# A change to a kernel

A Trainium2 kernel in raw Bass. Each change is traced through the code before it is run; then its result is given, and at the end why.

## The inputs

From the reference program:

~~~python
kernel_name = 'mk_gnn_preln_d4_gnn_r32_810ac8'
~~~

The reference program's inputs, by name, type and shape:

~~~text
x: float32 [3125, 64]
src: int32 [103125]
dst: int32 [103125]
edge_attr_64: float32 [103125, 64]
edge_attr_8: float32 [103125, 8]
edge_weight: float32 [103125]
L0_gnn_W: float32 [64, 64]
L0_gnn_a: float32 [1, 128]
L0_gnn_ln_gamma: float32 [64]
L0_gnn_ln_beta: float32 [64]
L1_gnn_Wk1: float32 [64, 64]
L1_gnn_Wk2: float32 [64, 64]
L1_gnn_Wk3: float32 [64, 576]
L1_gnn_Wv1: float32 [64, 64]
L1_gnn_Wv2: float32 [64, 64]
L1_gnn_Wv3: float32 [64, 576]
L1_gnn_W_logit: float32 [128, 4]
L1_gnn_W_out: float32 [576, 64]
L2_gnn_W: float32 [64, 64]
L2_gnn_a_src: float32 [64]
L2_gnn_a_dst: float32 [64]
L2_gnn_b: float32 [64]
L3_gnn_attn_w: float32 [128]
~~~

## The kernel

This version passes the check below. Parts that the changes do not touch are left out, as marked.

~~~python
from contextlib import ExitStack, contextmanager
import concourse.bass as bass
from concourse import mybir
P = 128
N, D, E = 3125, 64, 103125
NB = -(-N // P)
NP = NB * P
W = 808
K = 4
T = W // K
TW = K * P
S = 8
# ... lines 13 to 15 left out
G1 = GN - P
KE = GE // P
WD = 20
WN = -(-N // WD)
BW = NB * WD
SL = 360
WIDE = 16
assert GN + WN - 1 <= SL and SL % 8 == 0
COLS = 512
NJ = -(-N // COLS)
CROW = 3126
CSIZE = NP * N
FAR = 1.0e9
BIG = 1.0e30
EPS = 1e-5
HEADS = ((0, 10), (10, 28), (28, 46), (46, 64))
ORDER = (0, 2, 1, 3)
# ... lines 33 to 39 stand in the diff
    def __init__(self, eng, sem):
        self.eng, self.sem, self.n, self.var = eng, sem, 0, None
    def ran(self, ins):
        ins.then_inc(self.sem, 1)
        self.n += 1
    def settle(self):
        if self.var is None:
            if self.n:
                self.eng.wait_ge(self.sem, self.n)
        else:
            self.eng.wait_ge(self.sem, self.var + self.n)
    def do(self, ins):
        self.ran(ins)
        self.settle()
    @contextmanager
    def loop(self, trips, steps):
        n = self.n
# ... lines 57 to 61 left out
def build(nc, x_in, src_in, dst_in, dst_before, dst_after, ea64, ea8, ew, w0, a0, gam, bet, wk1, wk2, wk3, wv1, wv2, wv3,
          wlog, wout, w2, a2s, a2d, b2, aw3, const, out):
# ... lines 64 to 76 left out
    hs_dump = nc.dram_tensor("hs_dump", (T, D, TW), F32).ap()
    run_rows = nc.dram_tensor("run_rows", (P * W, D), F32).ap()
    run_v = run_rows.rearrange("(p c) f -> p (c f)", p=P)
    with ExitStack() as ctx:
        def sb(name, shape, dt=F32):
            return ctx.enter_context(nc.sbuf_tensor(name, shape, dt))
        def sem(name):
            return ctx.enter_context(nc.semaphore(name))
        cst = sb("cst", [P, C_ALL])
        ident = cst[:, C_ID:C_ID + P]
        nid = cst[:, C_NID:C_NID + NB]
# ... lines 88 to 136 left out
        cb.at = NP
# ... lines 138 to 141 left out
        walkc = cb(C_END - C_ALL)
        iota, group_c = walkc[:, 0:COLS], walkc[:, COLS:COLS + 6]
        iota20, minus = cb(COLS), cb(P)
# ... lines 145 to 152 left out
        iota16 = cb(COLS, F16)
# ... lines 154 to 156 left out
        cb.at = NP
        fbuf = [cb(4 * BW).rearrange("p (s f) -> p s f", s=4) for _ in range(2)]
        assert cb.at <= NP + 4 * 2 * GE
        cb.at = NP
# ... lines 161 to 169 left out
        ht = big_m[0:D, :]
        ctile4 = [*ctile, m_row[:, 0:N], spare]
        unused = big_m.bitcast(BF16)[:, 0:N]
        stile4 = [*stile, spare, m_row[:, 0:N]]
        mask4 = [*mask, *(v.bitcast(BF16)[:, 0:N] for v in ptile)]
        ot = arena[0:D + 1, NP + 2 * N:NP + 2 * N + NP]
        mx = [sb(f"mx{i}", [P, 4]) for i in range(4)]
        slope_score = sb("slope_score", [P, NB])
        lw = [sb(f"lw{i}", [P, D + 1]) for i in range(2)]
        mxt = sb("mxt", [P, NB])
        tmp_n = sb("tmp_n", [P, NB, D])
        agg = sb("agg", [P, NB, D + 1])
        diag0, frow = (agg[:, :, :].rearrange("p b f -> p (b f)")[:, i * P:(i + 1) * P] for i in range(2))
        junk_w = tmp_n[:, :, :].rearrange("p b f -> p (b f)")[:, 0:W]
        c1 = Carve()
        logit = c1(W * 4).rearrange("p (c h) -> p c h", h=4)
        w1, wb = c1(P), c1(P)
# ... lines 187 to 193 stand in the diff
            c.at = stage_at
            return c
        cs = stage()
        raw, square = cs(W * S), cs(W * S)
        parts = [[cs(W * S, BF16) for _ in range(3)], [cs(W * S, BF16) for _ in range(2)]]
        parts[1].append(square[:, 0:W * S // 2].bitcast(BF16))
        cw = stage()
        wk3n, wv3n = cw(9 * D), cw(9 * D)
# ... lines 202 to 208 stand in the diff
        prod = [cw(TW) for _ in range(2)]
        xs = [cw(K * D) for _ in range(2)]
        xd = [cw(K * D) for _ in range(2)]
        first = [cw(K * D) for _ in range(2)]
        u = [cw(K * D) for _ in range(2)]
        gidx = [sb(f"gidx{i}", [P, K], I32) for i in range(2)]
        cm = stage()
        wedge, gate, last_of = cm(W), cm(W), cm(W)
        scan = cm(W)
        fwd = [cm(W) for _ in range(4)]
        seg = cm(4 * W).rearrange("p (c h) -> p c h", h=4)
        c3 = stage()
        xs2 = [c3(K * D) for _ in range(2)]
        hv = [c3(TW) for _ in range(2)]
        xa = [c3(K * D) for _ in range(2)]
        x0 = [c3(K * D) for _ in range(2)]
        xat = [c3(TW) for _ in range(2)]
        x0t = [c3(TW // 2) for _ in range(2)]
        sht2 = [c3(TW, BF16) for _ in range(2)]
        dt_ = [c3(TW) for _ in range(2)]
        vt = [*(c3(TW) for _ in range(4)), c3(TW // 2)]
        msgt = c3(TW // 2)
        run = [c3(K * D) for _ in range(2)]
# ... lines 232 to 239 left out
        banks = ctx.enter_context(nc.psum_tensor("banks", [P, 8 * COLS], F32))
        ps = [banks[:, i * COLS:(i + 1) * COLS] for i in range(8)]
# ... lines 242 to 244 left out
        loaded, wloaded, consts = sem("loaded"), sem("wloaded"), sem("consts")
# ... lines 246 to 268 left out
        sp_go = sem("sp_go")
        masked, maxed = sem("masked"), sem("maxed")
        arg_ready, exp_ready, p_ready, pv_done = (
            sem("arg_ready"), sem("exp_ready"), sem("p_ready"), sem("pv_done"))
        mt_ps, mt_sb, diag_sb, mrow_ps, mrow_sb = (
            sem("mt_ps"), sem("mt_sb"), sem("diag_sb"), sem("mrow_ps"), sem("mrow_sb"))
        ot_sb, agg_ps = sem("ot_sb"), sem("agg_ps")
        act_q, act_a = sem("act_q"), sem("act_a")
        table_out = sem("table_out")
        ea_in = [sem(f"ea_in{i}") for i in range(2)]
        gathered = [sem(f"gathered{i}") for i in range(2)]
        xs_out = [sem(f"xs_out{i}") for i in range(2)]
        hs_out = [sem(f"hs_out{i}") for i in range(2)]
        u_ready, ut_ps, ut_sb = sem("u_ready"), sem("ut_ps"), sem("ut_sb")
        idx_ready = sem("idx_ready")
        sht_in = [sem(f"sht_in{i}") for i in range(2)]
        h1_ps, h1_sb, h2k_ps, h2v_ps, h2k_sb, h2v_sb = (
# ... lines 286 to 291 stand in the diff
        tile_in = [sem(f"tile_in{i}") for i in range(2)]
        hidden_in = [sem(f"hidden_in{i}") for i in range(2)]
        xa_sb, xa_ps, xat_sb = sem("xa_sb"), sem("xa_ps"), sem("xat_sb")
        tv_ps, y_ps, dt_sb, vt_sb, msg_ps, msg_sb, msgx_ps, run_sb = (
            sem("tv_ps"), sem("y_ps"), sem("dt_sb"), sem("vt_sb"), sem("msg_ps"), sem("msg_sb"),
            sem("msgx_ps"), sem("run_sb"))
        half_ps = sem("half_ps")
        run_out = [sem(f"run_out{i}") for i in range(2)]
        carry_out, sums_in = sem("carry_out"), sem("sums_in")
        mrow_ready = sem("mrow_ready")
        x_ready, x_out = sem("x_ready"), sem("x_out")
        def barrier(eng, k):
            eng.drain().then_inc(phase, 1)
            eng.wait_ge(phase, 5 * k)
        def at(sem_, value, eng):
            if not (isinstance(value, int) and value <= 0):
                eng.wait_ge(sem_, value)
# ... lines 309 to 311 left out
        def each(first, last, body):
            for b in range(first, last):
                body(b, b % 4, b // 4, b // 2)
        @block.sync
        def _(sp):
            sp.dma_start(walkc, const[:, C_ALL:C_END]).then_inc(walk_in, 16)
# ... lines 318 to 325 left out
            sp.dma_start(cst[:, :], const[:, 0:C_ALL]).then_inc(consts, 16)
# ... lines 327 to 333 left out
            sp.dma_start(wtmp[:, 0, :], w0).then_inc(wloaded, 16)
            sp.dma_start(wtmp[:, 1, :], w2).then_inc(wloaded, 16)
            with nc.allow_non_contiguous_dma(reason="columns of 64 numbers"):
                for k in range(2):
                    sp.dma_start(vtmp[:, 0, k:k + 1], a0[0, k * D:(k + 1) * D].rearrange("(d o) -> d o", o=1)).then_inc(wloaded, 16)
                sp.dma_start(vtmp[:, 1, 0:1], a2s.rearrange("(d o) -> d o", o=1)).then_inc(wloaded, 16)
                sp.dma_start(vtmp[:, 1, 1:2], a2d.rearrange("(d o) -> d o", o=1)).then_inc(wloaded, 16)
                for k in range(2):
                    sp.dma_start(main[:, 2, D + k:D + k + 1], aw3[k * D:(k + 1) * D].rearrange("(d o) -> d o", o=1)).then_inc(wloaded, 16)
            for dest, row in ((gamb, gam), (betb, bet), (b2b, b2)):
                sp.dma_start(dest[:, :], row.rearrange("(o d) -> o d", o=1).to_broadcast([P, D])).then_inc(wloaded, 16)
            sp.wait_ge(setup_d, 2)
            sp.dma_start(h_table[NP:HROWS, :], zeros[:, 0:D]).then_inc(table_out, 16)
            def flush(q, par):
# ... lines 348 to 350 left out
                sp.dma_start(slots_v[:, bass.ds(q * 4, 4), :], fbuf[par]).then_inc(flushed[par], 16)
# ... lines 352 to 363 left out
            def load_pass(rows, tiles, arrived, used, base):
                n = len(tiles)
                def one(b, r, quarter=None, half=None):
# ... lines 367 to 370 left out
                    sp.dma_start(tiles[r % n], rows[bass.ds(b, 1), :, :].rearrange("o p f -> (o p) f")).then_inc(arrived[r % n], 16)
# ... lines 372 to 374 left out
            def load4(b, r):
                sp.dma_start(ctile4[r % 4], c_rows[bass.ds(b, 1), :, :].rearrange("o p f -> (o p) f")).then_inc(c4_in[r % 4], 16)
            def store_mask(b, r):
# ... lines 378 to 380 left out
                sp.dma_start(mask_rows[bass.ds(b, 1), :, :].rearrange("o p f -> (o p) f"), mask[r % 2]).then_inc(mask_out[r % 2], 16)
# ... lines 382 to 395 left out
                sp.wait_ge(mask_out[par], 16 * (13 - par))
            barrier(sp, 2)
            sp.dma_start(raw, ea8).then_inc(split_in, 16)
            sp.wait_ge(h_ready, 2)
            sp.dma_start(h_table[0:NP, :].rearrange("(b p) f -> p b f", p=P), h[:, :, :]).then_inc(table_out, 16)
            for v in range(2):
                for k in range(3):
                    sp.wait_ge(split_sb, 3 * v + k + 1)
                    sp.dma_start(sh_rows[v, k * S:(k + 1) * S, :].rearrange("s (g n) -> (s g) n", g=P // S), parts[v][k]).then_inc(split_out, 16)
            sp.wait_ge(table_out, 32)
            sp.wait_ge(split_out, 16 * 6)
            barrier(sp, 3)
            sp.wait_ge(setup_p, 1)
            for k in range(2):
                r = slice(k * D, (k + 1) * D)
                sp.dma_start(w1[r, 0:D], wk1).then_inc(wloaded, 16)
                sp.dma_start(w1[r, D:P], wv1).then_inc(wloaded, 16)
# ... lines 413 to 420 stand in the diff
            wout_v = wout[D:D * 9, :].rearrange("(d s) o -> s d o", s=S)
            for s_ in range(S):
                half = s_ % 2
                sp.dma_start(wo[s_ // 2][half * D:(half + 1) * D, :], wout_v[s_]).then_inc(wloaded, 16)
            def p1_load(t, par):
                sp.dma_start(eat[par], ea64[bass.ds(t, 1), :, :].rearrange("o p f -> (o p) f")).then_inc(ea_in[par], 16)
            def p1_first(t, par):
                sp.dma_start(first[par], placed_v[:, bass.ds(t * (K * D), K * D)]).then_inc(first_in[par], 16)
            def p1_components(t, par):
                for k in range(2):
                    sp.dma_start(sht[par][D * k:D * k + 3 * S, :], sh_rows[0, :, bass.ds(t * TW, TW)]).then_inc(sht_in[par], 16)
            def p1_rows(t, par, n):
                sp.wait_ge(gathered[par], n)
                sp.dma_start(xs_dump[:, bass.ds(t * (K * D), K * D)], xs[par]).then_inc(xs_out[par], 16)
            def p1_value(t, par):
                sp.wait_ge(h2v_sb, t + 1)
                sp.dma_start(hs_dump[bass.ds(t, 1), :, :].rearrange("o d n -> (o d) n"), h2v[par][0:D, :]).then_inc(hs_out[par], 16)
            full = K * 16
# ... lines 439 to 454 left out
            for t in range(T):
                p1_turn(t, t % 2, (t // 2 + 1) * full, t + 2 < T)
            p1_value(T - 1, 1)
            for par in range(2):
                sp.wait_ge(xs_out[par], 16 * (T // 2))
                sp.wait_ge(hs_out[par], 16 * (T // 2))
# ... lines 461 to 464 left out
            def p2_rows(t, par):
                sp.dma_start(xs2[par], xs_dump[:, bass.ds(t * (K * D), K * D)]).then_inc(tile_in[par], 16)
            def p2_hidden(t, par):
                for k in range(2):
                    sp.dma_start(hv[par][k * D:(k + 1) * D, :], hs_dump[bass.ds(t, 1), :, :].rearrange("o p f -> (o p) f")).then_inc(hidden_in[par], 16)
                    sp.dma_start(sht2[par][D * k:D * k + 3 * S, :], sh_rows[1, :, bass.ds(t * TW, TW)]).then_inc(hidden_in[par], 16)
            def p2_store(t, par):
                sp.wait_ge(run_sb, t + 1)
                sp.dma_start(run_v[:, bass.ds(t * (K * D), K * D)], run[par]).then_inc(run_out[par], 16)
# ... lines 474 to 488 left out
            for i in range((T - 6) // 2):
                for r in range(2):
                    p2_turn(i * 2 + (4 + r), r)
            p2_turn(T - 2, 0)
            p2_turn(T - 1, 1, rows=False)
            for t in range(T - 3, T):
                p2_store(t, t % 2)
            for par in range(2):
                sp.wait_ge(run_out[par], 16 * (T // 2))
# ... lines 498 to 508 left out
        def _(pool):
# ... lines 510 to 513 left out
            for i in range(-(-WN // WIDE)):
                if i >= 2:
                    pool.wait_ge(relaid_sb, 2 * i - 2)
                for w in range(i * WIDE, min(i * WIDE + WIDE, WN)):
                    pool.indirect_dma_start(out=win[i % 2][:, (w % WIDE) * BW:(w % WIDE + 1) * BW], out_offset=None, in_=slots,
                                            in_offset=bass.IndirectOffsetOnAxis(ap=slot_i[:, w:w + 1], axis=0)).then_inc(win_in[i % 2], 16)
                if i == 1:
                    pool.wait_ge(rows_ready, 1)
                for b in range(3 * i - 3, min(3 * i, NB)) if i else ():
                    if b >= 3:
                        pool.wait_ge(row_counted, b - 2)
                    pool.indirect_dma_start(out=found[b % 3], out_offset=None, in_=dst_in,
                                            in_offset=bass.IndirectOffsetOnAxis(ap=row_i[:, b:b + 1], axis=0)).then_inc(row_found[b % 3], 16)
            barrier(pool, 1)
            barrier(pool, 2)
            for b in range(NB):
                pool.indirect_dma_start(out=placed, out_offset=bass.IndirectOffsetOnAxis(ap=start_i[:, b:b + 1], axis=0),
# ... lines 531 to 533 left out
            pool.indirect_dma_start(out=seed[:, :], out_offset=None, in_=h_table,
                                    in_offset=bass.IndirectOffsetOnAxis(ap=dsti[:, 0:1], axis=0)).then_inc(seed_in, 16)
            for v in (wb, wl, k3[4], wo[4], wo[5], sht[0], sht[1]):
                z = pool.memset(v, 0.0)
            z.then_inc(setup_p, 1)
            def p1_gather(t, par, n):
# ... lines 540 to 545 left out
                for k in range(K):
                    pool.indirect_dma_start(out=xs[par][:, k * D:(k + 1) * D], out_offset=None, in_=h_table,
                                            in_offset=bass.IndirectOffsetOnAxis(ap=gidx[par][:, k:k + 1], axis=0)).then_inc(gathered[par], 16)
            p1_gather(0, 0, None)
            p1_gather(1, 1, None)
            for i in range((T - 2) // 2):
# ... lines 552 to 558 left out
            def p2_xa(t, par, n):
# ... lines 560 to 563 left out
                ac = logit[:, bass.ds(t * K, K), :]
                o = xa[par].rearrange("p (c f) -> p c f", c=K)
                i0 = xs2[par].rearrange("p (c f) -> p c f", c=K)
                for hd, (lo, hi) in enumerate(HEADS):
                    pool.tensor_tensor(o[:, :, lo:hi], i0[:, :, lo:hi], ac[:, :, hd:hd + 1].to_broadcast([P, K, hi - lo]), ALU.mult)
                pool.tensor_tensor(x0[par].rearrange("p (c f) -> p c f", c=K), i0, ac[:, :, 0:1].to_broadcast([P, K, D]), ALU.mult).then_inc(xa_sb, 1)
            p2_xa(0, 0, 16)
            p2_xa(1, 1, 16)
            for i in range((T - 2) // 2):
# ... lines 573 to 576 left out
            pool.indirect_dma_start(out=run_rows, out_offset=bass.IndirectOffsetOnAxis(ap=first_end[:, 0:1], axis=0),
                                    in_=carryc[:, :], in_offset=None, compute_op=ALU.add, oob_is_err=True).then_inc(carry_out, 16)
            pool.wait_ge(carry_out, 16)
            for b in range(NB):
                pool.indirect_dma_start(out=got[:, b, :], out_offset=None, in_=run_rows,
                                        in_offset=bass.IndirectOffsetOnAxis(ap=end_i[:, b:b + 1], axis=0)).then_inc(sums_in, 16)
# ... lines 583 to 586 left out
        def _(pe):
            pe.wait_ge(setup_d, 3)
            def over_groups(dest, left, right):
                for h, n in enumerate((P, G1)):
                    last = pe.matmul(dest, left(h, n), right[h][0:n, :], start=h == 0, stop=h == 1)
                return last
# ... lines 593 to 605 left out
            def step(s, r):
# ... lines 607 to 611 left out
                for k in range(KE):
                    last = pe.matmul(ps[4 + r % 2][:, 0:BW], row_hot[r][:, k * P:(k + 1) * P], col_hot[r][:, k * BW:(k + 1) * BW],
                                     start=k == 0, stop=k == KE - 1)
                last.then_inc(counted_ps, 1)
# ... lines 616 to 624 left out
            pe.wait_ge(wloaded, 16 * 11)
            for k in range(2):
                last = pe.transpose(ps[1 + k][0:D, 0:D], wtmp[:, k, :], ident[0:D, 0:D])
            last.then_inc(setup_a, 1)
# ... lines 629 to 632 left out
            def node_stage(k, layer):
                pe.wait_ge(h_ready, layer + 1)
                for b in range(NB):
                    last = pe.transpose(ps[b // 4][0:D, (b % 4) * P:(b % 4 + 1) * P], h[:, b, :], ident)
                    if b % 4 == 3 or b == NB - 1:
                        last.then_inc(ht_ps, 1)
                pe.wait_ge(ht_sb, NJ * (k + 1))
                for b in range(NB):
                    last = pe.matmul(ps[b // 7][:, (b % 7) * (D + 2):(b % 7 + 1) * (D + 2)], ht[:, b * P:(b + 1) * P], main[:, k, :],
                                     start=True, stop=True)
                    if b % 7 == 6 or b == NB - 1:
                        last.then_inc(proj_ps, 1)
                for j in range(NJ):
                    if j == 4:
                        pe.wait_ge(proj_sb, 4 * (k + 1))
                    n = min(COLS, NP - j * COLS)
                    pe.matmul(ps[(4 + j) % 8][:, 0:n], vrep[:, k, :], ht[:, j * COLS:j * COLS + n], start=True, stop=True).then_inc(brow_ps, 1)
            def sums(base, rows):
                def body(b, par, i):
# ... lines 652 to 654 left out
                    for j in range(NJ):
                        n = min(COLS, N - j * COLS)
                        last = pe.matmul(ps[j][0:rows, 0:n], lw[par][:, 0:rows], ptile[par][:, j * COLS:j * COLS + n],
                                         start=isinstance(b, int) and b == 0, stop=isinstance(b, int) and b == NB - 1)
                    last.then_inc(pv_done, 1)
# ... lines 660 to 665 left out
            def back(k, rows):
                pe.wait_ge(ot_sb, NJ * (k + 1))
                pe.wait_ge(ot_clear, k + 1)
                for b in range(NB):
                    last = pe.transpose(ps[b // 7][:, (b % 7) * rows:(b % 7 + 1) * rows], ot[0:rows, b * P:(b + 1) * P], ident[0:rows, 0:rows])
                    if b % 7 == 6 or b == NB - 1:
                        last.then_inc(agg_ps, 1)
# ... lines 673 to 675 left out
            pe.matmul(ps[3][:, 0:NB], cst[:, C_AFTER:C_AFTER + P], upto[:, 1:NB + 1], start=True, stop=False)
            pe.matmul(ps[3][:, 0:NB], cst[:, C_WRAP:C_WRAP + P], upto[:, 0:NB], start=False, stop=True).then_inc(shifted, 1)
# ... lines 678 to 680 left out
            barrier(pe, 2)
            barrier(pe, 3)
            pe.wait_ge(weights_in, 1)
            def p1_turned(t):
                pe.wait_ge(sht_in[t % 2], (t // 2 + 1) * 32)
                for j in range(2):
                    at(bt_sb, t * 4 + j - 1, pe)
                    tb(t, j)
            def tb(t, j):
                rows = slice(D * (j % 2), D * (j % 2 + 1))
                pe.matmul(ps[5 + j % 2][:, :], sel[rows, j, :], sht[t % 2][rows, :], start=True, stop=True).then_inc(tb_ps, 1)
            def kmm(t, j):
                pe.wait_ge(bt_sb, t * 4 + j + 1)
                for k in range(2):
                    last = pe.matmul(ps[7][k * D:(k + 1) * D, 0:TW // 2], k3[j], bt[j][:, k * (TW // 2):(k + 1) * (TW // 2)], start=j == 0, stop=j == 3)
                return last
            def p1_second(t):
# ... lines 698 to 722 stand in the diff
                pe.wait_ge(h2k_sb, t + 1)
                for k in range(2):
                    pe.matmul(ps[7][k * D:(k + 1) * D, TW // 2:TW], k3[4], h2k[t % 2][:, k * (TW // 2):(k + 1) * (TW // 2)], start=True, stop=True)
                kmm(t, 0)
# ... lines 727 to 746 stand in the diff
                    for j in (2, 3):
                        pe.wait_ge(bt_sb, (t - 1) * 4 + j - 1)
                        tb(t - 1, j)
                    p1_half(t - 1)
            barrier(pe, 4)
            def flip(n, out_rows, src, cols):
                pe.wait_ge(chain_d, n)
                pe.transpose(out_rows, src, ident[0:cols, 0:cols]).then_inc(chain_p, 1)
            flip(1, ps[0][0:4, 0:P], repl[:, 0:4], P)
            flip(2, ps[1][0:4, 0:P], repl[:, 4:8], P)
            for k in range(4):
                flip(3 + 2 * k, ps[2][0:4, 0:P], tail4[:, :], P)
                lo = 0 if k % 2 == 0 else 1
                flip(4 + 2 * k, ps[3][:, 0:4], chainr[0:4, lo:lo + P], 4)
            barrier(pe, 5)
            def p2(t, par, front, heavy, late, n=None):
# ... lines 763 to 770 left out
                def y(j):
                    rows = slice(j % 2 * D, (j % 2 + 1) * D)
                    if j < 4:
                        last = pe.matmul(ps[5 + j % 2][:, :], v3[j][rows, :], hv[q][rows, :], start=True, stop=True)
                    else:
                        for half in range(2):
                            last = pe.matmul(ps[1][half * D:(half + 1) * D, 0:TW // 2], v3[4][rows, 0:D],
                                             hv[q][rows, half * (TW // 2):(half + 1) * (TW // 2)], start=True, stop=True)
                    last.then_inc(y_ps, 1)
                def om(j):
                    for k in range(2):
                        if j < 4:
                            last = pe.matmul(ps[2][k * D:(k + 1) * D, 0:TW // 2], wo[j], vt[j][:, k * (TW // 2):(k + 1) * (TW // 2)], start=j == 0, stop=False)
                        else:
                            last = pe.matmul(ps[2][k * D:(k + 1) * D, 0:TW // 2], wo[4 + k], vt[4], start=False, stop=True)
                    return last
# ... lines 787 to 797 left out
                if front:
# ... lines 799 to 801 left out
                    for g in range(2):
                        pe.transpose(ps[1][:, g * P:(g + 1) * P], x0[par][:, g * P:(g + 1) * P], ident)
                    for g in range(2):
                        last = pe.transpose(ps[0][:, g * P:(g + 1) * P], xa[par][:, g * P:(g + 1) * P], ident)
                    last.then_inc(xa_ps, 1)
# ... lines 807 to 811 left out
                if late:
# ... lines 813 to 815 left out
                    for g in range(2):
                        last = pe.transpose(ps[7][:, g * P:(g + 1) * P], msgt[:, g * P:(g + 1) * P], ident)
                    last.then_inc(msgx_ps, 1)
# ... lines 819 to 840 left out
            for i in range((T - 4) // 2):
                for r in range(2):
                    p2(i * 2 + (4 + r), r, True, True, True, i * 64 + 192)
            p2(T, 0, False, True, True)
            p2(T + 1, 1, False, False, True)
            barrier(pe, 6)
            flip(11, ps[0][0:D, 0:P], repl[:, :], P)
            flip(12, ps[1][0:D, 0:P], run[1][:, (K - 1) * D:K * D], P)
            flip(13, ps[2][:, 0:D], chainr[0:D, 0:P], D)
            barrier(pe, 7)
            for k, layer in enumerate((2, 3)):
                node_stage(1 + k, layer)
                pe.wait_ge(maxed, NB * (k + 1))
                for b in range(NB):
                    last = pe.transpose(ps[b // 4][:, (b % 4) * P:(b % 4 + 1) * P], big_m[:, b * P:(b + 1) * P], ident)
                    if b % 4 == 3 or b == NB - 1:
                        last.then_inc(mt_ps, 1)
                pe.wait_ge(mt_sb, NJ * (k + 1))
                for j in range(NJ):
                    n = min(COLS, NP - j * COLS)
                    pe.wait_ge(diag_sb, NJ * k + j + 1)
                    pe.matmul(ps[j][:, 0:n], ones[:, :], m_row[:, j * COLS:j * COLS + n], start=True, stop=True).then_inc(mrow_ps, 1)
# ... lines 863 to 867 left out
        def _(act):
# ... lines 869 to 871 left out
            def node_stage(k):
                for j in range(NJ):
                    n = min(COLS, NP - j * COLS)
                    act.wait_ge(ht_ps, NJ * k + j + 1)
                    act.activation(ht[:, j * COLS:j * COLS + n], ps[j][0:D, 0:n], ACT.Copy).then_inc(ht_sb, 1)
                for j in range(NJ):
                    n = min(COLS, NP - j * COLS)
                    act.wait_ge(brow_ps, NJ * k + j + 1)
                    act.activation(brow[:, j * COLS:j * COLS + n], ps[(4 + j) % 8][:, 0:n], ACT.Copy).then_inc(brow_sb, 1)
            def evac(k, rows):
                act.wait_ge(pv_done, NB * (k + 1))
                for j in range(NJ):
                    n = min(COLS, N - j * COLS)
                    act.activation(ot[0:rows, j * COLS:j * COLS + n], ps[j][0:rows, 0:n], ACT.Copy).then_inc(ot_sb, 1)
# ... lines 886 to 890 left out
            def distance(s, r):
                at(left_ready, s - 3, act)
                for k in range(3):
                    last = act.activation(apart[r % 4][:, k * P:(k + 1) * P], iota16[:, 0:P], ACT.Abs, bias=minus_key[:, k, bass.ds(s, 1)])
                last.then_inc(apart_sb, 1)
# ... lines 896 to 933 left out
            l0_mask(0, 0, 0, 0)
            l0_mask(1, 1, 0, 0)
            l0_score(0, 0)
            l0_mask(2, 2, 0, 1)
            l0_score(1, 1)
            l0_turn(0, 0, 0, 0)
            l0_turn(1, 1, 0, 0)
            each(2, NB - 3, l0_turn)
            l0_exp(NB - 3, (NB - 3) % 4)
            l0_score(NB - 1, (NB - 1) % 4)
            l0_exp(NB - 2, (NB - 2) % 4)
            l0_exp(NB - 1, (NB - 1) % 4)
            evac(0, D)
            deviation(2)
            deviation(3)
            barrier(act, 2)
            barrier(act, 3)
# ... lines 951 to 958 stand in the diff
                at(bt_sb, t * 4 - 4, act)
                at(half_k, t - 1, act)
                act.activation(h2k[par], ps[3][:, :], ACT.Gelu_apprx_tanh).then_inc(h2k_sb, 1)
                act.wait_ge(h2v_ps, t + 1)
                at(hs_out[par], t // 2 * 16, act)
# ... lines 964 to 984 stand in the diff
            act.wait_ge(act_q, 2)
            act.activation(logit, logit, ACT.Sqrt).then_inc(act_a, 1)
            barrier(act, 5)
            def p2(t, par, front, late):
                wait = lambda s_, v: at(s_, v, act)
                if late:
                    wait(msg_ps, t - 1)
                    wait(msgx_ps, t - 2)
                    act.activation(msgt, ps[2][:, 0:TW // 2], ACT.Copy).then_inc(msg_sb, 1)
                if front:
                    wait(xa_ps, t + 1)
                    wait(dt_sb, (t - 1) * 4)
                    for half in range(2):
                        for k in range(2):
                            copied = act.activation(xat[par][half * D:(half + 1) * D, k * (TW // 2):(k + 1) * (TW // 2)],
                                                    ps[0][k * D:(k + 1) * D, 0:TW // 2], ACT.Copy)
                    copied.then_inc(xat_sb, 1)
                    wait(vt_sb, (t - 1) * 5)
                    act.activation(x0t[par], ps[1][:, 0:TW // 2], ACT.Copy).then_inc(xat_sb, 1)
# ... lines 1004 to 1007 left out
            for i in range((T - 4) // 2):
                for r in range(2):
                    p2(i * 2 + (4 + r), r, True, True)
            p2(T, 0, False, True)
            p2(T + 1, 1, False, True)
            barrier(act, 6)
            barrier(act, 7)
            for k, layer in enumerate((2, 3)):
                deviation(4 + k)
                node_stage(1 + k)
                for j in range(NJ):
                    n = min(COLS, NP - j * COLS)
                    act.wait_ge(mrow_ps, NJ * k + j + 1)
                    act.activation(big_m[:, j * COLS:j * COLS + n], ps[j][:, 0:n], ACT.Copy).then_inc(mrow_sb, 1)
                def score(b, r):
                    act.activation(stile4[r], big_m[:, 0:N], ACT.Identity,
                                   bias=proj[:, bass.ds(b, 1), D:D + 1].rearrange("p b f -> p (b f)")).then_inc(scored, 1)
# ... lines 1025 to 1044 left out
        def _(dve):
# ... lines 1046 to 1084 left out
            ran(V.tensor_copy(out=sel[:, :, :], in_=cst[:, C_SEL:C_SEL + 4 * P].rearrange("p (j m) -> p j m", j=4)))
# ... lines 1086 to 1114 left out
            def hot(s, r):
                at(counted_ps, s - 3, dve)
                for k in range(3, KE):
                    V.tensor_scalar(row_hot[r][:, k * P:(k + 1) * P], iota16[:, 0:P], row_key[:, k, bass.ds(s, 1)], None, ALU.is_equal)
                for k in range(KE):
                    made = V.tensor_scalar(col_hot[r][:, k * BW:(k + 1) * BW], iota16[:, 0:BW], col_key[:, k, bass.ds(s, 1)], None, ALU.is_equal)
                made.then_inc(hot_ready, 1)
            def total(s, j, n):
# ... lines 1123 to 1128 left out
                else:
                    add = V.scalar_tensor_tensor(fbuf[j // 4][:, j % 4, :], fbuf[(j - 1) % 8 // 4][:, (j - 1) % 4, :], keep[:, bass.ds(s, 1)],
# ... lines 1131 to 1145 left out
            ran(V.tensor_scalar(diag0, ident, firstc[:, 0:1], None, ALU.mult))
# ... lines 1147 to 1167 left out
            ran(V.tensor_copy(out=main[:, 2, 0:D], in_=ident[0:D, 0:D]))
# ... lines 1169 to 1229 left out
            def l0_top(b, r, between=None):
                sc = proj[:, bass.ds(b, 1), D:D + 1].rearrange("p b f -> p (b f)")
# ... lines 1232 to 1247 left out
            def l0_back(b, r):
# ... lines 1249 to 1255 left out
                V.tensor_scalar(lw[par][:, 0:D], proj[:, bass.ds(b, 1), 0:D].rearrange("p b f -> p (b f)"), m[:, 2:3], None, ALU.mult).then_inc(p_ready, 1)
# ... lines 1257 to 1290 left out
            def split_components():
                dve.wait_ge(split_in, 16)
                do(V.tensor_tensor(square, raw, raw, ALU.mult))
                for v, (high, mid, low) in zip((square, raw), parts):
                    V.tensor_copy(out=high, in_=v).then_inc(split_sb, 1)
                    dve.wait_ge(split_sb, 1 if v is square else 4)
                    do(V.tensor_tensor(v, v, high, ALU.subtract))
                    V.tensor_copy(out=mid, in_=v).then_inc(split_sb, 1)
                    dve.wait_ge(split_sb, 2 if v is square else 5)
                    V.tensor_tensor(low, v, mid, ALU.subtract).then_inc(split_sb, 1)
            split_components()
            barrier(dve, 3)
            dve.wait_ge(wloaded, 16 * (11 + 25))
            for j in range(4):
                for half in range(2):
                    cols = wk3n[half * D:(half + 1) * D, D:9 * D].rearrange("p (d s) -> p d s", s=S)[:, :, 2 * j + half]
                    ran(V.tensor_copy(out=k3[j][half * D:(half + 1) * D, :], in_=cols))
# ... lines 1308 to 1313 stand in the diff
                if c == 0:
                    before, keep = (seed[:, :], None) if isinstance(t, int) and t == 0 else (xd[1 - par][:, (K - 1) * D:K * D], 0)
                    if keep is None:
                        return V.tensor_copy(out=xd[par][:, 0:D], in_=before)
                else:
                    before = xd[par][:, (c - 1) * D:c * D]
                return V.scalar_tensor_tensor(xd[par][:, c * D:(c + 1) * D], before, same_prev[:, bass.ds(t * K + c, 1)],
                                              first[par][:, c * D:(c + 1) * D], ALU.mult, ALU.add)
            def both(t, par, n):
                dve.wait_ge(gathered[par], n)
                at(ut_ps, t - 1, dve)
                V.tensor_tensor(u[par], xs[par], xd[par], ALU.mult).then_inc(u_ready, 1)
            def indices(t, par):
                V.tensor_copy(out=gidx[par][:, :], in_=srci[:, bass.ds(t * K, K)]).then_inc(idx_ready, 1)
            def times(t, j):
                dve.wait_ge(tb_ps, t * 4 + j + 1)
# ... lines 1330 to 1332 left out
            def product(t, par):
                dve.wait_ge(yk_ps, t + 1)
                dve.wait_ge(ut_sb, t + 1)
                at(lg_ps, t - 1, dve)
                V.tensor_tensor(prod[par].rearrange("p (o n) -> p o n", o=2), ps[7].rearrange("p (o n) -> p o n", o=2),
                                ut[par].rearrange("p (o n) -> p o n", o=1).to_broadcast([P, 2, TW // 2]), ALU.mult).then_inc(prod_sb, 1)
            def p1(t):
                heavy, late, front, q = 0 <= t - 1 < T, 0 <= t - 2 < T, t + 1 < T, (t + 1) % 2
# ... lines 1341 to 1362 left out
                if t + 3 < T:
                    indices(t + 3, q)
            full = K * 16
# ... lines 1366 to 1368 left out
            for t in range(-1, T + 2):
# ... lines 1370 to 1387 left out
            def segments(gates, chain_gates, first, op0, op1):
                for hd in range(4):
                    do(V.tensor_tensor_scan(scan, gates, logit[:, :, hd], first, op0, op1))
# ... lines 1391 to 1398 left out
                for hd in range(4):
                    do(V.tensor_tensor_scan(fwd[hd], gates, logit[:, :, hd], carry4[:, hd:hd + 1], op0, op1))
# ... lines 1401 to 1417 left out
            V.tensor_tensor(logit, logit, seg, ALU.subtract).then_inc(act_q, 1)
            dve.wait_ge(act_a, 1)
            do(V.tensor_tensor(logit, logit, per_edge(wedge), ALU.mult))
# ... lines 1421 to 1423 left out
            do(V.tensor_tensor(logit, logit, seg, ALU.mult))
            V.tensor_scalar(logit, logit, 0.0, None, ALU.max).then_inc(act_q, 1)
            barrier(dve, 5)
            do(V.memset(run[1], 0.0))
            def p2(t, par, heavy, late, n):
# ... lines 1429 to 1435 left out
                def values(j):
# ... lines 1437 to 1441 left out
                    else:
                        V.tensor_tensor(vt[4], ps[1][:, 0:TW // 2], x0t[q], ALU.mult).then_inc(vt_sb, 1)
# ... lines 1444 to 1450 left out
                if late:
# ... lines 1452 to 1456 left out
                    for c in range(K):
                        before = run[par][:, (c - 1) * D:c * D] if c else run[q][:, (K - 1) * D:K * D]
                        step = V.scalar_tensor_tensor(run[par][:, c * D:(c + 1) * D], before, same_prev[:, bass.ds((t - 2) * K + c, 1)],
                                                      ps[7][:, c * D:(c + 1) * D], ALU.mult, ALU.add)
                        if c < K - 1:
# ... lines 1462 to 1474 left out
            for i in range((T - 4) // 2):
                for r in range(2):
                    p2(i * 2 + (4 + r), r, True, True, i * 16 + 16)
            p2(T, 0, True, True, 16 * (T // 2 - 1))
            p2(T + 1, 1, False, True, 16 * (T // 2 - 1))
# ... lines 1480 to 1494 left out
            for k, layer in enumerate((2, 3)):
# ... lines 1496 to 1499 left out
                def score(b):
                    return proj[:, bass.ds(b, 1), D:D + 1].rearrange("p b f -> p (b f)")
# ... lines 1502 to 1513 left out
                for j in range(NJ):
                    n = min(4, NB - 4 * j)
                    dve.wait_ge(mt_sb, NJ * k + j + 1)
                    V.tensor_tensor(m_row[:, 4 * j * P:(4 * j + n) * P].rearrange("p (b n) -> p b n", b=n),
                                    ident.rearrange("p (o n) -> p o n", o=1).to_broadcast([P, n, P]),
# ... lines 1519 to 1526 left out
                def mid(b, r):
                    dve.wait_ge(scored, b + (NB * (1 + k) + 1))
                    V.scalar_tensor_tensor(stile4[r], brow[:, 0:N], slope_score[:, bass.ds(b, 1)], stile4[r], ALU.add, ALU.max).then_inc(arg_ready, 1)
                def rear(b, r, half):
# ... lines 1531 to 1535 left out
                    V.tensor_scalar(lw[par][:, 0:D], proj[:, bass.ds(b, 1), 0:D].rearrange("p b f -> p (b f)"), 1.0, None, ALU.mult).then_inc(p_ready, 1)
# ... lines 1537 to 1563 left out
_INPUTS = ("x", "src", "dst", "dst_before", "dst_after", "edge_attr_64", "edge_attr_8", "edge_weight",
# ... lines 1565 to 1567 left out
           "L3_gnn_attn_w", "const")
def kernel(**inputs):
# ... lines 1570 to 1579 left out
    arrays["src"], arrays["dst"] = src.reshape(P, W), dst.reshape(P, W)
    arrays["dst_before"] = np.concatenate([np.full(1, -1, dst.dtype), dst[:-1]]).reshape(P, W)
    arrays["dst_after"] = np.concatenate([dst[1:], np.full(1, -1, dst.dtype)]).reshape(P, W)
    ea64 = rows(arrays["edge_attr_64"], 0, (P, T, K, D))[:, :, list(ORDER), :].reshape(P, T, 2, 2, D)
    arrays["edge_attr_64"] = ea64.transpose(1, 2, 4, 3, 0).reshape(T, P, TW // 2)
    ea8 = rows(arrays["edge_attr_8"], 0, (P, T, K, S))[:, :, list(ORDER), :]
    arrays["edge_attr_8"] = ea8.transpose(3, 1, 2, 0).reshape(P, W * S)
    arrays["edge_weight"] = rows(arrays["edge_weight"], 0, (P, W))
    const = np.zeros((P, C_END), np.float32)
    p = np.arange(P)[:, None]
    const[:, C_ID:C_ID + P] = np.eye(P)
    const[:, C_ALL:C_GROUP] = np.arange(COLS)[None, :]
    group = p + P * np.arange(2)[None, :]
    const[:, C_GROUP:C_GROUP + 2] = np.where(group < GN - 1, WD * group, FAR)
    const[:, C_GROUP + 2:C_GROUP + 4] = WD * (group - 1)
    const[:, C_GROUP + 4:C_GROUP + 6] = np.where(group < GN - 1, 0.0, FAR)
    for part in range(3):
# ... lines 1597 to 1602 stand in the diff
    arrays["const"] = const
    nc = bacc.Bacc("TRN2", target_bir_lowering=False, num_devices=1)
    feed, args = {}, []
    for name in _INPUTS:
        a = np.ascontiguousarray(arrays[name])
        feed[f"in_{name}"] = a
        args.append(nc.dram_tensor(f"in_{name}", a.shape, mybir.dt.from_np(a.dtype), kind="ExternalInput").ap())
    out = nc.dram_tensor("out", (N, D), mybir.dt.float32, kind="ExternalOutput").ap()
    build(nc, *args, out)
    return run_bass_kernel_spmd(nc, [feed], core_ids=[0]).results[0]["out"]
~~~

## The check

Each version is built for the chip and then run in the instruction-level simulator with its race detector on. The run must end, and the outputs must be finite and agree with the reference within bounds. A version can fail by a data race, a semaphore race, a deadlock, NaN or inf, wrong values, a read of memory that it has not written, or a refusal by the build. The simulator fills memory that was never written with NaN and refuses most reads of bytes that still belong to an earlier tile.

## Change 1, to the kernel above

~~~diff
--- before.py
+++ after.py
@@ -33,7 +33,8 @@
 HROWS = NP + P
 C_ID, C_SEL, C_NID = 0, P, P + 4 * P
 C_AFTER, C_WRAP = C_NID + NB, C_NID + NB + P
-C_ALL = C_WRAP + P
+C_FOLD = C_WRAP + P
+C_ALL = C_FOLD + 16 * K
 C_GROUP = C_ALL + COLS
 C_END = C_GROUP + 6
 class Steps:
@@ -187,7 +188,7 @@
         k3 = [c1(D) for _ in range(5)]
         v3 = [c1(P) for _ in range(5)]
         wo = [c1(D) for _ in range(6)]
-        wl = c1(P).rearrange("p (o n) -> p o n", o=2)
+        wl = c1(2 * P).rearrange("p (q o n) -> p q o n", q=4, o=2)
         stage_at = c1.at
         def stage():
             c = Carve()
@@ -202,7 +203,8 @@
         eat = [cw(TW // 2) for _ in range(2)]
         sht = [cw(TW, BF16) for _ in range(2)]
         ut = [cw(TW // 2) for _ in range(2)]
-        h1 = cw(TW)
+        h1 = [cw(TW) for _ in range(2)]
+        lgt = cw(P)
         h2k = [cw(TW) for _ in range(2)]
         h2v = [cw(TW) for _ in range(2)]
         bt = [cw(TW) for _ in range(4)]
@@ -286,6 +288,7 @@
             sem("h1_ps"), sem("h1_sb"), sem("h2k_ps"), sem("h2v_ps"), sem("h2k_sb"), sem("h2v_sb"))
         tb_ps, bt_sb, half_k, yk_ps, prod_sb, lg_ps, lg_sb = (
             sem("tb_ps"), sem("bt_sb"), sem("half_k"), sem("yk_ps"), sem("prod_sb"), sem("lg_ps"), sem("lg_sb"))
+        fold_ps, fold_sb = sem("fold_ps"), sem("fold_sb")
         chain_d, chain_p = sem("chain_d"), sem("chain_p")
         split_in, ot_clear, weights_in = sem("split_in"), sem("ot_clear"), sem("weights_in")
         split_sb, split_out = sem("split_sb"), sem("split_out")
@@ -413,8 +416,8 @@
                 sp.dma_start(wb[0:D, r], wk2).then_inc(wloaded, 16)
                 sp.dma_start(wk3n[r, :], wk3).then_inc(wloaded, 16)
                 sp.dma_start(wv3n[r, :], wv3).then_inc(wloaded, 16)
-                sp.dma_start(wl[r, 0, 4 * k:4 * k + 4], wlog[D:2 * D, :]).then_inc(wloaded, 16)
-                sp.dma_start(wl[r, 1, 4 * k:4 * k + 4], wlog[0:D, :]).then_inc(wloaded, 16)
+                sp.dma_start(wl[r, 0, 0, 4 * k:4 * k + 4], wlog[D:2 * D, :]).then_inc(wloaded, 16)
+                sp.dma_start(wl[r, 0, 1, 4 * k:4 * k + 4], wlog[0:D, :]).then_inc(wloaded, 16)
             sp.dma_start(wb[D:P, 0:D], wv2).then_inc(wloaded, 16)
             for k in range(2):
                 sp.dma_start(wo[4 + k][k * D:(k + 1) * D, :], wout[0:D, :]).then_inc(wloaded, 16)
@@ -698,25 +701,34 @@
                 pe.wait_ge(h1_sb, t + 1)
                 at(h2k_sb, t, pe)
                 at(h2v_sb, t, pe)
-                pe.matmul(ps[3][:, :], wb[0:D, :], h1[0:D, :], start=True, stop=True).then_inc(h2k_ps, 1)
-                pe.matmul(ps[4][:, :], wb[D:P, :], h1[D:P, :], start=True, stop=True).then_inc(h2v_ps, 1)
+                pe.matmul(ps[3][:, :], wb[0:D, :], h1[t % 2][0:D, :], start=True, stop=True).then_inc(h2k_ps, 1)
+                pe.matmul(ps[4][:, :], wb[D:P, :], h1[t % 2][D:P, :], start=True, stop=True).then_inc(h2v_ps, 1)
             def p1_hidden(t):
                 pe.wait_ge(ea_in[t % 2], (t // 2 + 1) * 16)
                 at(h1_sb, t, pe)
+                at(ut_sb, t - 1, pe)
+                at(fold_sb, (t - 5) // 4, pe)
                 for k in range(2):
                     last = pe.matmul(ps[1 + k][:, 0:TW // 2], w1[k * D:(k + 1) * D, :], eat[t % 2][k * D:(k + 1) * D, :], start=True, stop=True)
                 last.then_inc(h1_ps, 1)
             def p1_logits(t):
                 pe.wait_ge(prod_sb, t + 1)
+                at(lg_sb, t // 4, pe)
                 for g in range(2):
                     for o in range(2):
-                        last = pe.matmul(ps[0][:, 256 + g * D:256 + (g + 1) * D], prod[t % 2][:, o * (TW // 2) + g * P:o * (TW // 2) + (g + 1) * P], wl[:, o, :],
-                                         start=o == 0, stop=o == 1)
+                        part = 2 * g + o
+                        last = pe.matmul(ps[0][32 * part:32 * part + 32, 0:P], wl[:, t % 4, o, :], prod[t % 2][:, o * (TW // 2) + g * P:o * (TW // 2) + (g + 1) * P],
+                                         start=t % 4 == 0, stop=t % 4 == 3 or t == T - 1)
                 last.then_inc(lg_ps, 1)
+            def p1_fold(k):
+                pe.wait_ge(lg_sb, k + 1)
+                at(fold_sb, k, pe)
+                pe.matmul(ps[2][:, TW // 2:TW // 2 + 16 * K], lgt, cst[:, C_FOLD:C_FOLD + 16 * K], start=True, stop=True).then_inc(fold_ps, 1)
             def p1_transpose(t):
                 pe.wait_ge(u_ready, t + 1)
+                at(ut_sb, t, pe)
                 for g in range(2):
-                    last = pe.transpose(ps[0][:, g * P:(g + 1) * P], u[t % 2][:, g * P:(g + 1) * P], ident)
+                    last = pe.transpose(ps[1][:, TW // 2 + g * P:TW // 2 + (g + 1) * P], u[t % 2][:, g * P:(g + 1) * P], ident)
                 last.then_inc(ut_ps, 1)
             def p1_half(t):
                 at(prod_sb, t, pe)
@@ -727,20 +739,23 @@
                 kmm(t, 1).then_inc(half_k, 1)
             def edge(t):
                 return 0 <= t < T
-            for t in range(-1, T + 3):
+            def group_done(t):
+                return edge(t) and (t % 4 == 3 or t == T - 1)
+            for t in range(-1, T + 4):
+                if edge(t + 1):
+                    p1_hidden(t + 1)
                 if edge(t - 1):
                     p1_turned(t - 1)
                 if edge(t):
                     p1_second(t)
-                if edge(t + 1):
-                    p1_hidden(t + 1)
                 if edge(t - 2):
                     kmm(t - 2, 2)
                     kmm(t - 2, 3).then_inc(yk_ps, 1)
-                at(ut_sb, min(t, T), pe)
-                at(lg_sb, t - 3, pe)
                 if edge(t - 3):
                     p1_logits(t - 3)
+                pe.wait_ge(h1_sb, min(t + 2, T))
+                if group_done(t - 4):
+                    p1_fold((t - 4) // 4)
                 if edge(t):
                     p1_transpose(t)
                 if edge(t - 1):
@@ -951,8 +966,8 @@
             act.wait_ge(setup_p, 1)
             def p1_hidden(t):
                 act.wait_ge(h1_ps, t + 1)
-                at(h2v_ps, t, act)
-                act.activation(h1.rearrange("p (k n) -> p k n", k=2), banks[:, COLS:3 * COLS].rearrange("p (k n) -> p k n", k=2)[:, :, 0:TW // 2],
+                at(h2v_ps, t - 1, act)
+                act.activation(h1[t % 2].rearrange("p (k n) -> p k n", k=2), banks[:, COLS:3 * COLS].rearrange("p (k n) -> p k n", k=2)[:, :, 0:TW // 2],
                                ACT.Gelu_apprx_tanh).then_inc(h1_sb, 1)
             def p1_second(t, par):
                 act.wait_ge(h2k_ps, t + 1)
@@ -964,21 +979,29 @@
                 act.activation(h2v[par][0:D, :], ps[4][0:D, :], ACT.Gelu_apprx_tanh).then_inc(h2v_sb, 1)
             def keep_logits(t):
                 act.wait_ge(lg_ps, t + 1)
-                act.activation(logit[:, bass.ds(t * K, K), :].rearrange("p (g c) h -> p g (c h)", g=2), ps[0][:, 256:256 + P].rearrange("p (g n) -> p g n", g=2)[:, :, 0:8], ACT.Copy).then_inc(lg_sb, 1)
+                at(fold_ps, t // 4, act)
+                act.activation(lgt, ps[0][:, 0:P], ACT.Copy).then_inc(lg_sb, 1)
+            def keep_folded(k):
+                n = min(4, T - 4 * k) * K
+                act.wait_ge(fold_ps, k + 1)
+                act.activation(logit[:, 4 * k * K:4 * k * K + n, :].rearrange("p c h -> p (c h)"), ps[2][:, TW // 2:TW // 2 + n * 4], ACT.Copy).then_inc(fold_sb, 1)
             def p1_turned(t, par):
+                act.wait_ge(ut_ps, t + 1)
                 at(prod_sb, t - 1, act)
-                act.activation(ut[par], ps[0][:, 0:TW // 2], ACT.Copy).then_inc(ut_sb, 1)
-            for t in range(-1, T + 3):
-                if 0 <= t < T:
-                    p1_second(t, t % 2)
+                act.activation(ut[par], ps[1][:, TW // 2:TW], ACT.Copy).then_inc(ut_sb, 1)
+            def group_done(t):
+                return 0 <= t < T and (t % 4 == 3 or t == T - 1)
+            for t in range(-1, T + 4):
                 if 0 <= t + 1 < T:
                     p1_hidden(t + 1)
                 if 0 <= t < T:
-                    act.wait_ge(ut_ps, t + 1)
-                if 0 <= t - 3 < T:
+                    p1_second(t, t % 2)
+                if group_done(t - 3):
                     keep_logits(t - 3)
                 if 0 <= t < T:
                     p1_turned(t, t % 2)
+                if group_done(t - 4):
+                    keep_folded((t - 4) // 4)
             barrier(act, 4)
             act.wait_ge(act_q, 1)
             act.activation(logit, logit, ACT.Exp).then_inc(act_a, 1)
@@ -1308,6 +1331,8 @@
                     cols = wv3n[:, D:9 * D].rearrange("p (d s) -> p d s", s=S)[:, :, 2 * j + half]
                     ran(V.tensor_copy(out=v3[j][:, half * D:(half + 1) * D], in_=cols))
             ran(V.tensor_copy(out=k3[4][0:D, :], in_=wk3n[0:D, 0:D]))
+            for q in range(1, 4):
+                ran(V.tensor_copy(out=wl[:, q, :, 8 * q:8 * q + 8], in_=wl[:, 0, :, 0:8]))
             ran(V.tensor_copy(out=v3[4][:, 0:D], in_=wv3n[:, 0:D]))
             signal(weights_in)
             def fill(t, par, c):
@@ -1597,6 +1622,11 @@
         for s in range(S):
             for at_ in (0, D):
                 const[at_ + part * S + s, C_SEL + (s // 2) * P + (s % 2) * D:C_SEL + (s // 2) * P + (s % 2 + 1) * D] = 1.0
+    for g in range(2):
+        for o in range(2):
+            for tile in range(4):
+                for n in range(8):
+                    const[32 * (2 * g + o) + 8 * tile + n, C_FOLD + 16 * tile + 8 * g + n] = 1.0
     const[:, C_NID:C_NID + NB] = p + P * np.arange(NB)[None, :]
     const[:, C_AFTER:C_AFTER + P] = np.eye(P, k=1)
     const[P - 1, C_WRAP] = 1.0
~~~

### Trace

1. Hunks in order.
- `C_FOLD` takes 16*K = 64 new columns of `cst`; `C_ALL`, `C_GROUP` and `C_END` move.
- `wl` becomes [P,4,2,32], 256 floats where there were 128.
- `h1` becomes two buffers; `lgt` (128 floats) is new.
- Semaphores `fold_ps` and `fold_sb` are new.
- SP loads `wl` block q=0.
- PE: `h1[t % 2]`; `p1_hidden` (banks 1, 2) gains two waits; logits go to bank 0 in four partition groups; `p1_fold` writes bank 2 columns 256:320; the transpose moves to bank 1 columns 256:512; the loop is reordered and one trip longer.
- ACT: `h1[t % 2]`, `keep_logits` into `lgt`, `keep_folded` into `logit`, `p1_turned` from bank 1, loop reordered.
- DVE copies `wl` to q=1..3.
- The host fills the fold constant.

2. Sizes. W=808, K=4, T=202, TW=512. Groups are k=0..50; group 50 holds tiles 200 and 201 only, since 201 % 4 = 1. The `cst` tail is filled from `const[:, 0:C_ALL]`, and the array is zeroed to `C_END` before the new ones are written. Growth is 256 B in `cst`. The first-pass stage grows by 512 + 128 floats plus the `wl` shift of 128. It is about 11,000 floats by the printed lines, whereas stage `cs` needs 808*8*2 + 5*3232 = 29,088, so only the 512 B shift of `cs` can matter to the arena. The arena size and `Carve` are left out, so no total can be formed.

3. Who writes `wl`? Pool memsets all 256 columns, and SP waits `setup_p` before its DMAs into `wl[r, 0, o, 4k:4k+4]`. DVE waits for 16*36 on `wloaded`; the count of DMAs did not change. Then `wl[:, q, :, 8*q:8*q+8]` is [P,2,8], matching `wl[:, 0, :, 0:8]`, and the target does not overlap the source. The copies precede `signal(weights_in)`, which PE waits on. For q=3 the columns are 24:32, the end of the block.

4. Does the new logit matmul compute the same numbers? The old one was `prod.T @ wl`, edges on partitions, summed over o. The new one is `wl.T @ prod`: weights [128,32], moving [128,128], output partitions 32*part..+32. Row 8*(t%4)+n gets tile t, and the other 24 rows get zeros added. Starting partitions 0, 32, 64, 96 with 32 columns are legal column tiles by the Trainium skill's TensorE page. Each part is one whole quadrant, so its `start` clears only its own bits; the PSUM page makes the zero region bank × written quadrants. Four open groups in bank 0 thus do not clear each other. No other first-pass write goes to bank 0 now.

5. Is the short group stale? `start=t % 4 == 0` at tile 200 overwrites all 32 rows, zeros included; tile 201 adds and stops. Rows 16:32 are zeros, hence finite.

6. Fold: out[e, c] = sum over rows of `lgt[row, e]` × const[row, c]. Row 32*(2g+o)+8*tile+n maps to column 16*tile+8g+n, so o=0 and o=1 are summed. `logit` flattened over (c h) from chunk 4k*K has tile*16 + (2g + n//4)*4 + n%4 = 16*tile+8g+n. The old write put tile t at t*K with (g c) h, the same place. For k=50, n = 2*4 = 8, 32 columns, chunks 800:808. In bounds.

7. Bank 1 and bank 2 between PE and ACT. PE step t: `p1_hidden(t+1)` waits `ut_sb` >= t, so ACT has read transpose t-1. Before `p1_transpose(t)` stands `pe.wait_ge(h1_sb, min(t + 2, T))`, so ACT has read hidden t+1. At t=0: `h1_sb` >= 2, tiles 0 and 1 read. At t=201: `h1_sb` >= 202. Transpose also waits `ut_sb` >= t. Each bank is free of ACT when PE writes.

8. Does the fold meet the next hidden in bank 2? Fold k is issued at t=4k+7, behind the same `h1_sb` wait. The next hidden is tile 4k+9 at step 4k+8, waiting `fold_sb` >= (4k+4)//4 = k+1. Tile 9 waits 1; tile 8 waits 0 and runs before fold 0. Fold 49 is at step 203 and fold 50 at 205 = T+3, inside the loop, with no hidden after. `at(fold_sb, k)` covers fold 50 over fold 49's columns.

9. Bank 0 and `lgt`. Logits of tile 4k wait `lg_sb` >= k; group k-1 is kept at ACT step 4k+2, while PE reaches tile 4k at step 4k+3. ACT reads after `lg_ps` >= 4k+4, and the next PE write needs the new `lg_sb`. `keep_logits(4k+3)` waits `fold_ps` >= k, so `lgt` was consumed. For tile 201 it waits 50 at step 204, fold 49 being at 203. Fold 50 waits `lg_sb` >= 51, reached at 204.

10. `h1` reuse. ACT hidden of tile t+1 writes buffer (t+1)%2, last read by PE second(t-1); `at(h2v_ps, t - 1, act)` with t+1 gives >= t. Matmuls complete in order, so the key half is done too. PE reads after `h1_sb` >= t+1. Each is one increment per tile.

11. Deadlock, middle step t=100. PE hidden(101) needs `h1_sb` 101, `ut_sb` 100 and `fold_sb` 24 (group 23, kept at step 99): all from ACT steps up to 99. ACT hidden(101) then needs that and `h2v_ps` 100 from PE step 99. PE second(100) needs `h2k_sb` and `h2v_sb` 100, from ACT step 99. ACT second(100) needs `half_k` 99 (PE step 99) and `bt_sb` 396. PE logits(97) need `prod_sb` 98, made from `yk_ps` 98 at PE step 99. PE transpose(100) needs `u_ready` 101. ACT `p1_turned(100)` needs `ut_ps` 101 and `prod_sb` 99; that product needs `yk_ps` 99, issued by PE at step 100 before the transpose. PE `p1_half(99)` needs `prod_sb` 99 and does not wait on a later ACT step. No cycle shows. First step t=-1: hidden(0), then `wait_ge(h1_sb, 1)`, which ACT's step -1 meets. Last steps: the wait is on T, already met.

12. SP refills `eat` in `p1_turn`, mostly left out. PE now issues hidden(t+1) before `p1_turned(t-1)` and second(t); a refill depending on those two of the same step would block, but the printed `t + 2 < T` argument suggests a load two ahead, and nothing printed shows such a dependency. Any left-out wait on the old `lg_sb` total of 202 would now starve at 51; none is printed, and `product` uses `lg_ps`, still one per tile.

13. `logit` consumers. ACT writes it with `keep_folded(50)` at step 205, before `barrier(act, 4)`, whose drain precedes the phase increment. The Exp then waits `act_q`. The printed `segments` code is used ahead of `act_q`; its own barrier line is left out.

14. Weighing. Banks, parity, counts, the short group and the index map all close. The riskiest new access is the hidden matmul into banks 1 and 2 beside ACT's reads of the transpose and fold; it is closed by `at(ut_sb, t - 1, pe)` and `at(fold_sb, (t - 5) // 4, pe)`, with `pe.wait_ge(h1_sb, min(t + 2, T))` for the opposite direction. What remains is arena space and unseen waits. The forecast is a pass.

Verdict before the run: it passes the check (chance of passing: 82 in 100).

### Result

The version passed the check.

## Why change 1 passed

A near version deadlocked:

~~~text
DeadlockException: Deadlock detected!
simulate(): machine quiescent with 13 timeline(s) still parked — deadlock:
  Core 0: PE waits for ACT, ACT waits for PE.
  Core 0: PE is stuck at I-13141 (Matmult, kernel.py:712): fold_sb (Sem208) is 0 and must be >= 1. ACT I-33885 (Activation, kernel.py:987) would add 1, but comes 25 instructions after I-33844, where ACT is stuck; 50 more instructions would add to it.
  Core 0: ACT is stuck at I-33844 (EventSemaphore, just before kernel.py:970): h1_ps (Sem194) is 6 and must be >= 7. PE I-13142 (Matmult, kernel.py:712) would add 1, but comes 1 instruction after I-13141, where PE is stuck; 195 more instructions would add to it.
[cut]
~~~

From that version to this one:

~~~diff
--- before.py
+++ after.py
@@ -708,5 +708,5 @@
                 at(h1_sb, t, pe)
                 at(ut_sb, t - 1, pe)
-                at(fold_sb, (t - 2) // 4, pe)
+                at(fold_sb, (t - 5) // 4, pe)
                 for k in range(2):
                     last = pe.matmul(ps[1 + k][:, 0:TW // 2], w1[k * D:(k + 1) * D, :], eat[t % 2][k * D:(k + 1) * D, :], start=True, stop=True)
~~~

The place most likely to break is bank 2, which now holds both the hidden tile (columns 0:256) and the fold result (256:320). `at(fold_sb, (t - 5) // 4, pe)` must come late enough to be reachable, yet early enough to keep the next hidden matmul off ACT's read.

A full group k (0 to 49) ends at tile 4k+3. `p1_fold(k)` and `keep_folded(k)` both stand at loop step 4k+7, after `p1_hidden(4k+8)`. So tile 4k+8 may ask only for k, and tile 4k+9 is the first that can ask for k+1. The passing line gives exactly that: tile 8 asks for 0, tile 9 for 1.

The near version's `(t - 2) // 4` asks for 1 already at tile 6, issued at step 5, while fold 0 comes at step 7. The message shows this: PE is stuck with `fold_sb` 0, needing 1, and ACT with `h1_ps` 6, needing 7, which is tile 6. The activation that would raise `fold_sb` comes 25 instructions after ACT's stop.

The opposite direction is held by `pe.wait_ge(h1_sb, min(t + 2, T))` before the fold.

The deciding rule comes from the code: each engine follows its program order, so a wait must not need an increment behind its own block. The bank rule, which forbids two engines in one bank × quadrant at once, comes from the Trainium skill's PSUM page.

On a chip. No chip run of this version is shown, and a pass in the simulator leaves that open.

The trace in hindsight. The forecast was right. Step 8 decided it, with "Tile 9 waits 1; tile 8 waits 0 and runs before fold 0". Step 11 tested the binding phase: hidden(101) asks for (101-5)//4 = 24, and group 23 is kept at step 99, before PE's step 100. The counts recomputed agree: 51 groups, folds 49 and 50 at steps 203 and 205, 29,088 floats for stage `cs`, about 11,000 for the first pass.

Steps 2, 12 and 13 rested on left-out lines (arena size, `p1_turn`, the barrier before `segments`). The pass settles for the simulator that space suffices and that no unseen wait starves.

To carry over. When a wait is added so that two results can share a PSUM bank across pipeline steps, write down the loop step at which each engine reaches the producer and the consumer. Then check the first tile whose wait value rises: its wait must not stand ahead of work of its own engine that the increment needs, and it must be issued before the first conflicting write.
